# A change to a kernel

A Trainium2 kernel in raw Bass. Each change is traced through the code before it is run; then its result is given, and at the end why.

## The inputs

From the reference program:

~~~python
kernel_name = 'mk_decoder_postln_d1_seqx_r4_37e981'
~~~

The reference program's inputs, by name, type and shape:

~~~text
x: float32 [16, 128, 256]
ctx_512: float32 [16, 128, 128]
itok_BxS2xS_0_7: int32 [16, 128, 128]
L0_attn_W_q: float32 [512, 256]
L0_attn_W_k: float32 [512, 256]
L0_attn_W_v: float32 [256, 256]
L0_attn_W_alpha_w: float32 [512, 256]
L0_attn_W_alpha_b: float32 [512]
L0_attn_W_o: float32 [256, 256]
L0_xattn_proj_in: float32 [8, 512, 256]
L0_xattn_proj_out: float32 [8, 256, 512]
L0_ffn_w1_w: float32 [1024, 256]
L0_ffn_w1_s: float32 [1024]
L0_ffn_w2_w: float32 [1024, 256]
L0_ffn_w2_s: float32 [1024]
L0_ffn_h1_w: float32 [1024, 1024]
L0_ffn_h1_s: float32 [1024]
L0_ffn_h2_w: float32 [1024, 1024]
L0_ffn_h2_s: float32 [1024]
L0_ffn_w3_w: float32 [256, 1024]
L0_ffn_w3_s: float32 [256]
~~~

## The kernel

This version passes the check below. Parts that the changes do not touch are left out, as marked.

~~~python
import math
from contextlib import ExitStack
import numpy as np
import concourse.bass as bass
from concourse import mybir
F32 = mybir.dt.float32
F32R = mybir.dt.float32r
I32 = mybir.dt.int32
ALU = mybir.AluOpType
ACT = mybir.ActivationFunctionType
AX_X = mybir.AxisListType.X
RMAX = bass.bass_isa.ReduceOp.max
P = 128
B, S, D = 16, 128, 256
H, DH = 8, 64
HD = H * DH
E, DX = 8, 512
F = 1024
DC, XC, FC = D // P, DX // P, F // P
J = 4
G = B // J
N = J * S
WP = 3 * HD + D
WX = DC * DX + XC * D
WF = 2 * DC * F + 2 * FC * F + FC * D
PIECE = 512
LN_EPS = 1e-5
EPS = 1e-8
SCALE = 1.0 / math.sqrt(DH)
LOWEST = -3.0e38
IDLE = 12
VANISH = EPS * 2.0 ** -26
PIECES = WF // PIECE
assert S == P and B * H == P and WF % PIECE == 0 and PIECES == 2 * (2 * 8 + 6)
def decoder_kernel(nc, x, xT, wproj, wo, wv_rows, wo_rows, alpha_b, ctx, itok, wx, wffn, ffn_s, w3_s, out):
    with ExitStack() as stack:
        base = [16512]
        def region(nbytes):
            at = base[0]
            base[0] += nbytes
            return at
        def at(name, offset, shape, dt=F32):
            return nc.alloc_sbuf_tensor_at(name, [P, *shape], dt, offset=offset)
        def at_r(name, offset, shape):
            return at(name, offset, shape, F32R)
        def both(name, offset, shape):
            return at(name + "_r", offset, shape, F32R), at(name + "_f", offset, shape)
        def sem(name):
            return stack.enter_context(nc.semaphore(name))
        o_x, o_xh, o_xl = region(B * D * 4), region(B * D * 4), region(B * D * 4)
        o_w, o_ha, o_hb = region(WF * 4), region(2 * FC * N * 4), region(2 * FC * N * 4)
        x_tok = at("x_tok", o_x, [B, D])
        xT_hi = at_r("xT_hi", o_xh, [DC, B * S])
        xT_lo = at_r("xT_lo", o_xl, [DC, B * S])
        def small(name, shape, dt=F32):
            return at(name, region(-(-4 * math.prod(shape) // 32) * 32), shape, dt)
        gates, ident, scales, neq = small("gates", [B, E]), small("ident", [P]), small("scales", [4, FC]), small("neq", [PIECES])
        expert_no = small("expert_no", [E])
        bn, mv, var_eps = small("bn", [J, 6]), small("mv", [J, 2]), small("var_eps", [J])
        rstd, neghalf, rstd_again = small("rstd", [J]), small("neghalf", [J]), small("rstd_again", [J])
        extremes, extreme, products = small("extremes", [3]), small("extreme", [3]), small("products", [2])
        wide_col, wide_all = small("wide_col", [1]), small("wide_all", [1])
        c_tok = small("c_tok", [B])
        flag, wide_flag = small("flag", [1], I32), small("wide_flag", [1], I32)
        stage = small("stage", [2, PIECE])
        assert base[0] <= 229344
        xs_hi = at_r("xs_hi", o_xh, [B, DC, S])
        xs_lo, x0T = both("xs_lo", o_xl, [B, DC, S])
        wp_hi = at_r("wp_hi", o_w, [DC, WP])
        wp_lo, wp_raw = both("wp_lo", o_w + 14336, [DC, WP])
        wo_hi = at_r("wo_hi", o_w + 28672, [DC, D])
        wo_lo, wo_raw = both("wo_lo", o_w + 30720, [DC, D])
# ... lines 73 to 88 left out
        v_rows = at("v_rows", o_w + 32768, [B, D])
        r_now, v_now, n_now, raw_now, mx_now, sg_now, w_row = (
            at(n, o_w + 49152 + 1024 * i, [D]) for i, n in enumerate(
                ["r_now", "v_now", "n_now", "raw_now", "mx_now", "sg_now", "w_row"]))
        r_heads = at("r_heads", o_w + 57344, [H, D])
        w_scratch = at("w_scratch", o_ha, [B, D])
        wx_hi = at_r("wx_hi", o_hb, [2, WX])
        wx_lo, wx_raw = both("wx_lo", o_hb + 2 * WX * 4, [2, WX])
        hx_hi = at_r("hx_hi", o_ha, [2, XC, N])
        hx_lo = at_r("hx_lo", o_ha + 2 * XC * N * 4, [2, XC, N])
        wf_hi, wf_raw = both("wf_hi", o_w, [WF])
        xf_hi, xf_wide = both("xf_hi", o_xh, [DC, N])
        xf_lo = at_r("xf_lo", o_xh + 4096, [DC, N])
        s3_b = at("s3_b", o_xh + 8192, [D])
# ... lines 103 to 110 left out
        bank = [stack.enter_context(nc.psum_tensor(f"bank{i}", [P, 512], F32)) for i in range(8)]
        v_dram = nc.dram_tensor("v_dram", (B, S, D), F32, kind="Internal").ap()
        r_dram = nc.dram_tensor("r_dram", (P, S, D), F32, kind="Internal").ap()
# ... lines 114 to 185 left out
        s_xTlo_ok = sem("xTlo_ok")
        s_up_mm = sem("up_mm")
        s_relu_ok = sem("relu_ok")
        s_hlo_ok = sem("hlo_ok")
        s_down_mm = sem("down_mm")
        s_gated_ok = sem("gated_ok")
        s_wxhi_ok = sem("wxhi_ok")
        s_wxlo_ok = sem("wxlo_ok")
        s_stage_used = sem("stage_used")
        s_st_cmp = sem("st_cmp")
        s_wide_c = sem("wide_c")
        s_wide_a = sem("wide_a")
        s_wide_f = sem("wide_f")
# ... lines 199 to 201 left out
        s_f_ve = sem("f_ve")
        s_f_rstd = sem("f_rstd")
# ... lines 204 to 228 left out
        def groups(eng, body, *more):
            with eng.Fori(0, G - 1) as g:
                body(g, False, *more)
            body(G - 1, True, *more)
        def groups_behind(eng, body):
            body(0, True, False)
            with eng.Fori(1, G - 1) as g:
                body(g, False, False)
            body(G - 1, False, True)
        def steps(eng, step):
            with eng.Fori(0, G - 1) as g:
                step(g, True)
            step(G - 1, False)
        def pairs_of_experts(eng, body):
            with eng.Fori(1, E // 2 - 1) as p:
                body(p, False)
            body(E // 2 - 1, True)
        IN, OUT = slice(0, DC * DX), slice(DC * DX, WX)
        COLS = {"q": (0, HD), "k": (HD, HD), "a": (2 * HD, HD), "v": (3 * HD, D)}
        UBANK = [bank[i] for i in (1, 2, 6, 7)]
        def row_products_dma(sp_, rows, done):
            with sp_.Fori(0, D) as i:
                sp_.wait_ge(s_fall_row, done + i + 1)
                sp_.dma_start(w_row[:, :], rows[bass.ds(i, 1), :].rearrange("o d -> (o d)").partition_broadcast(P)
                              ).then_inc(s_fall_rowin, 16)
# ... lines 254 to 272 left out
        def row_products(dve, dst, src, done):
            dve.sem_inc(s_fall_row, 1)
            with dve.Fori(0, D) as i:
                dve.wait_ge(s_fall_rowin, (done + i) * 16 + 16)
                for b in range(B):
                    last = dve.scalar_tensor_tensor(out=w_scratch[:, b], in0=src[:, b], scalar=1.0, in1=w_row[:, :], op0=ALU.mult, op1=ALU.mult,
                                                    accum_out=dst[:, b, bass.ds(i, 1)])
                last.then_inc(s_fall_row, 1)
            dve.wait_ge(s_fall_row, done // D * (D + 1) + D + 1)
# ... lines 282 to 330 left out
            def load_first(e):
                for i, part in enumerate((IN, OUT)):
                    sp_.dma_start(wx_raw[:, e, part], wx[e, :, part]).then_inc(wx_in[e][i], 16)
# ... lines 334 to 359 left out
            def load_expert(e, expert, units):
                sp_.wait_ge(s_up_mm, units * XC)
                sp_.dma_start(wx_raw[:, e, IN], wx[bass.ds(expert, 1), :, IN].rearrange("e p w -> p (e w)")).then_inc(wx_in[e][0], 16)
                sp_.wait_ge(s_down_mm, (units + 2) * J)
                sp_.dma_start(wx_raw[:, e, OUT], wx[bass.ds(expert, 1), :, OUT].rearrange("e p w -> p (e w)")).then_inc(wx_in[e][1], 16)
            load_expert(0, 2, 7)
            def pair(p, last):
                for u in range(8):
                    if not last or u < 6:
                        for i in range(2):
                            n = ((p - 1) * 8 + u) * 2 + i
                            sp_.wait_ge(s_stage_used, n + 1)
                            sp_.dma_start(stage[:, i], wffn[:, bass.ds(n * PIECE, PIECE)]).then_inc(stage_in[i], 16)
                    if u == 0:
                        load_expert(1, p * 2 + 1, p * 8)
                    if u == 4 and not last:
                        load_expert(0, p * 2 + 2, p * 8 + 4)
# ... lines 377 to 394 left out
        def _(pool):
# ... lines 396 to 403 left out
            def low_half(t):
                pool.wait_ge(s_xs_hi_ok, t + 1)
                tile = lambda x_: x_[:, bass.ds(t, 1)].rearrange("p o c s -> p (o c) s")
                pool.tensor_tensor(tile(xs_lo), tile(x0T), tile(xs_hi).bitcast(F32), ALU.subtract).then_inc(s_xs_lo_ok, 1)
            def low_v(n, g, c):
                pool.wait_ge(s_vhi_ok, n + 1)
                cols = bass.ds(g * N, N)
                pool.tensor_tensor(vT_lo[:, c, cols], vp[:, c], vT_hi[:, c, cols].bitcast(F32), ALU.subtract).then_inc(s_vlo_ok, 1)
            for j in range(J):
                low_half(j)
            def project(g, first, last):
                for j in range(J):
# ... lines 416 to 430 left out
                    elif not first and not last:
                        quarter = (g - 1) * 2 + j // 3
                        pool.wait_ge(s_wxhi_ok, quarter + 1)
                        a = bass.ds(quarter * (WX // 4), WX // 4)
                        pool.tensor_tensor(wx_lo[:, 0, a], wx_raw[:, 0, a], wx_hi[:, 0, a].bitcast(F32), ALU.subtract).then_inc(s_wxlo_ok, 1)
            groups_behind(pool, project)
            def expert_low(e, n):
                for c in range(4):
                    pool.wait_ge(s_wxhi_ok, n * 4 + c + 1)
                    a = slice(c * WX // 4, (c + 1) * WX // 4)
                    pool.tensor_tensor(wx_lo[:, e, a], wx_raw[:, e, a], wx_hi[:, e, a].bitcast(F32), ALU.subtract).then_inc(s_wxlo_ok, 1)
            def root(g):
                pool.wait_ge(s_ve_ok, g)
                pool.tensor_tensor(rstd[:, :], var_eps[:, :], neghalf[:, :], ALU.pow).then_inc(s_rstd_ok, 1)
            pool.wait_ge(s_ve_first, 1)
            pool.tensor_tensor(rstd[:, :], var_eps[:, :], neghalf[:, :], ALU.pow).then_inc(s_rstd_ok, 1)
            pool.wait_ge(s_again, 1)
            pool.tensor_tensor(rstd_again[:, :], var_eps[:, :], neghalf[:, :], ALU.pow).then_inc(s_again_ok, 1)
            pool.wait_ge(s_xn_ok, J)
            expert_low(1, 1)
            def step(g, front):
                if front:
                    root(g + 1)
            steps(pool, step)
            expert_low(0, 2)
            def pair(p, last):
                expert_low(1, p * 2 + 1)
                if not last:
                    expert_low(0, p * 2 + 2)
            pairs_of_experts(pool, pair)
            def ln_rstd(sem_in, sem_out, n, a=slice(0, J)):
                pool.wait_ge(sem_in, n)
                pool.tensor_tensor(rstd[:, a], var_eps[:, a], neghalf[:, a], ALU.pow).then_inc(sem_out, 1)
            ln_rstd(s_f_ve, s_f_rstd, 1)
            pool.wait_ge(s_wide_c, 1)
            pool.partition_all_reduce(wide_all[:, :], wide_col[:, :], P, RMAX).then_inc(s_wide_a, 1)
            pool.wait_ge(s_wide_f, 1)
            wide = pool.value_load(wide_flag[0:1, 0:1], min_val=0, max_val=1)
            def ffn(g, last, exact):
                if not last:
                    ln_rstd(s_f_ve, s_f_rstd, g + 2)
                for part in range(3 if last else 1):
                    ln_rstd(s_e_ve, s_e_rstd, g + 1 + part, (slice(0, 2), slice(2, 3), slice(3, 4))[part] if last else slice(0, J))
# ... lines 474 to 480 left out
        def _(act):
# ... lines 482 to 486 left out
            def high_half(t):
                tile = lambda x_: x_[:, bass.ds(t, 1)].rearrange("p o c s -> p (o c) s")
                act.activation(tile(xs_hi), tile(x0T), ACT.Copy).then_inc(s_xs_hi_ok, 1)
            def high_v(n, g, c):
                act.wait_ge(s_v_out, n + 3)
                act.activation(vT_hi[:, c, bass.ds(g * N, N)], vp[:, c], ACT.Copy).then_inc(s_vhi_ok, 1)
                act.wait_ge(s_vsize_ok, n + 2)
                act.activation(v_size[:, :], vp[:, c], ACT.Abs, accum_out=v_sizes[:, bass.ds(n, 1)]).then_inc(s_vsize_ok, 1)
            for n, name in enumerate("aqkv"):
                c0, cn = COLS[name]
                act.wait_ge(wp_in[n], 16)
                act.activation(wp_hi[:, :, c0:c0 + cn], wp_raw[:, :, c0:c0 + cn], ACT.Copy).then_inc(s_wp_hi_ok, 1)
                if n == 0:
                    act.wait_ge(s_x0T_in, 16)
                    for j in range(J):
                        high_half(j)
            def absolute(t, r):
                act.wait_ge(s_al_out, t + 3)
                act.wait_ge(s_sp_ok, t + 1)
                act.activation(sp[:, r], al[:, r], ACT.Abs).then_inc(s_abs_ok, 1)
            def exponential(t, r):
                act.wait_ge(s_abs_ok, t + 1)
                act.activation(sp[:, r], sp[:, r], ACT.Exp, scale=-1.0).then_inc(s_exp_ok, 1)
            def logarithm(t, r):
                act.wait_ge(s_exp_ok, t + 1)
                act.activation(sp[:, r], sp[:, r], ACT.Ln, bias=1.0).then_inc(s_ln_ok, 1)
            def project(g, first, last):
                for j in range(J):
# ... lines 515 to 543 left out
                    elif not first and not last:
                        for part in wx_in[0]:
                            act.wait_ge(part, 16)
                        a = bass.ds(((g - 1) * 2 + j // 3) * (WX // 4), WX // 4)
                        act.activation(wx_hi[:, 0, a], wx_raw[:, 0, a], ACT.Copy).then_inc(s_wxhi_ok, 1)
                    if j == 0 and last:
                        act.wait_ge(s_wo_in, 16)
                        act.activation(wo_hi[:, :, :], wo_raw[:, :, :], ACT.Copy).then_inc(s_wo_hi_ok, 1)
            groups_behind(act, project)
            def expert_high(e, n, parts=range(4)):
                for c in parts:
                    if c % 2 == 0:
                        act.wait_ge(wx_in[e][c // 2], (n - e) * 8 + 16)
                    a = slice(c * WX // 4, (c + 1) * WX // 4)
                    act.activation(wx_hi[:, e, a], wx_raw[:, e, a], ACT.Copy).then_inc(s_wxhi_ok, 1)
            for t in range(J):
                act.wait_ge(s_u_mm, t + 1)
                act.activation(u_sb[:, t], UBANK[t % 4][:, 0:D], ACT.Copy).then_inc(s_u_out, 1)
            act.wait_ge(s_tab_d, 2)
            act.activation(decT[:, :], decT[:, :], ACT.Exp).then_inc(s_tab_exp, 1)
            act.activation(betT[:, :], betT[:, :], ACT.Exp).then_inc(s_tab_exp, 1)
            for t in range(J, B):
                act.wait_ge(s_u_mm, t + 1)
                act.activation(u_sb[:, t], UBANK[t % 4][:, 0:D], ACT.Copy).then_inc(s_u_out, 1)
            expert_high(1, 1)
            def halves_x(g):
                for j in range(J):
                    act.wait_ge(s_xT_mm, g * J + j + 1)
                    act.activation(xT_hi[:, :, bass.ds((g * J + j) * S, S)], bank[4 + j][:, 0:D].rearrange("p (c s) -> p c s", c=DC),
                                   ACT.Copy).then_inc(s_xThi_ok, 1)
            def relu(unit, place, c, b):
                act.wait_ge(s_up_mm, unit * XC + c + 1)
                act.wait_ge(s_down_mm, (unit + 1) * J)
                act.activation(hx_hi[:, place, c], bank[b][:, :], ACT.Relu).then_inc(s_relu_ok, 1)
            def step(g, front):
                for c in range(XC):
                    relu(g * 2 + 1, 1, c, c % 2)
                    if c == 1:
                        if front:
                            halves_x(g + 1)
                        else:
                            expert_high(0, 2, (0, 1))
                for c in range(XC):
                    relu(g * 2 + 2, 0, c, c % 2)
                    if c == 1 and not front:
                        expert_high(0, 2, (2, 3))
            halves_x(0)
            for c in range(XC):
                relu(0, 0, c, 4 + c)
            steps(act, step)
            def keep(n0):
                for j in range(J):
                    act.wait_ge(s_f_xn, n0 + j + 1)
                    act.activation(x_tok[:, bass.ds(n0 + j, 1)].rearrange("p o d -> p (o d)"), xn2[:, j], ACT.Copy).then_inc(s_f_keep, 1)
            def norm2_T(n0, exact, done=s_f_xhi):
                for j in range(J):
                    act.wait_ge(s_f_T, n0 + j + 1)
                    src = bank[4 + j][:, 0:D].rearrange("p (c s) -> p c s", c=DC)
                    dst = (xf_hi if exact else xf_wide)[:, :, j * S:j * S + S]
                    act.activation(dst, src, ACT.Copy).then_inc(done, 1)
            def pair(p, last):
                for u in range(8):
                    if u < 7 or not last:
                        for c in range(XC):
                            relu(p * 8 + u + 1, (u + 1) % 2, c, c % 2)
                    if u == 1:
                        expert_high(1, p * 2 + 1)
                    if u == 5 and not last:
                        expert_high(0, p * 2 + 2)
                    if u == 7 and last:
                        keep(0)
                        norm2_T(0, True)
            pairs_of_experts(act, pair)
            act.wait_ge(s_wide_f, 1)
            wide = act.value_load(wide_flag[0:1, 0:1], min_val=0, max_val=1)
            def high(count, m):
                act.wait_ge(s_f_hf, count + 1 + 4)
                act.activation(ha_hi[:, m], hf[:, m % 3], ACT.Copy).then_inc(s_f_hi, 1)
            def ffn(g, last, exact):
                for n in range(3 * FC):
                    layer, m = divmod(n, FC)
                    if exact and n == FC:
                        high(g * FC + FC - 1, FC - 1)
                    act.wait_ge(s_f_mm, (g * 3 * FC + n) + 1)
                    if layer == 0:
                        act.wait_ge(s_f_hf, g * FC + m + 3)
                        act.activation(silu[:, m % 2], bank[2 * (m % 4)][:, :], ACT.Silu, scale=scales[:, 0, m:m + 1]).then_inc(s_f_silu, 1)
                        if exact and m > 0:
                            high(g * FC + m - 1, m - 1)
                    else:
                        b = bank[m % 4]
                        if exact:
                            scale = scales[:, 1 + layer, m:m + 1]
                            act.activation([hb_hi, ha_hi][layer - 1][:, m], b[:, :], ACT.Gelu, scale=scale).then_inc(s_f_hi, 1)
                            act.wait_ge(s_f_lo, g * 3 * FC + n + 1)
                            act.activation(hf[:, n % 3], b[:, :], ACT.Gelu, scale=scale).then_inc(s_l_out, 1)
                        else:
                            dst = [hb_wide, ha_wide][layer - 1]
                            act.activation(dst[:, m], b[:, :], ACT.Gelu, scale=scales[:, 1 + layer, m:m + 1]).then_inc(s_l_out, 1)
                    if n == 2 * FC - 1 and not last:
                        keep((g + 1) * J)
                        norm2_T((g + 1) * J, exact)
# ... lines 646 to 654 left out
        def _(pe):
            def product(dst, pairs, inc=None):
                for n, (a, b) in enumerate(pairs):
                    mm = pe.matmul(dst, a, b, start=(n == 0), stop=(n == len(pairs) - 1))
                if inc is not None:
                    mm.then_inc(inc, 1)
                return mm
            def three(a_hi, a_lo, b_hi, b_lo):
                return [(a_hi, b_hi), (a_hi, b_lo), (a_lo, b_hi)]
            def values(g):
                pe.wait_ge(s_wp_lo_ok, 4)
                pe.wait_ge(s_xs_lo_ok, g * J + J)
                for o in range(DC):
                    pe.wait_ge(s_v_out, g * DC + o + 1)
                    a = slice(3 * HD + o * P, 3 * HD + o * P + P)
                    rows = slice(g * J, g * J + J)
                    product(bank[6 + o][:, :].rearrange("p (j s) -> p j s", j=J), [pair for c in range(DC) for pair in three(
                        wp_hi[:, c, a], wp_lo[:, c, a], xs_hi[:, rows, c], xs_lo[:, rows, c])], s_v_mm)
            def project(t, n):
                r = t % 2
                c0, cn = COLS["aqk"[n]]
                pe.wait_ge(s_xs_lo_ok, t + 1)
                pe.wait_ge(s_wp_lo_ok, n + 1)
                pe.wait_ge((s_al_out, s_q_out, s_k_out)[n], t + 1)
                product(bank[r * 3 + n][:, :], [pair for c in range(DC) for pair in three(
                    xs_hi[:, t, c], xs_lo[:, t, c], wp_hi[:, c, c0:c0 + cn], wp_lo[:, c, c0:c0 + cn])],
                    (s_a_mm, s_q_mm, s_k_mm)[n])
# ... lines 682 to 689 left out
            def output(t):
                pe.wait_ge(s_u_out, t + 1)
                pe.wait_ge(s_vlo_ok, t // J * DC + DC + 2)
                a = slice(t * S, t * S + S)
                product(UBANK[t % 4][:, 0:D], [pair for c in range(DC) for pair in three(
                    vT_hi[:, c, a], vT_lo[:, c, a], wo_hi[:, c], wo_lo[:, c])], s_u_mm)
# ... lines 696 to 712 left out
            for i in range(3):
                mm = pe.transpose(bank[3][0:1, (i + 1) * P:(i + 1) * P + P], extremes[:, i:i + 1], ident[:, :])
            mm.then_inc(s_extremes_T, 1)
            for t in range(2 * J + 2, 4 * J):
                output(t)
# ... lines 718 to 721 left out
            def turned(g):
                for j in range(J):
                    pe.wait_ge(s_xn_ok, g * J + j + 1)
                    pe.transpose(bank[4 + j][:, 0:P], x_tok[:, g * J + j, 0:P], ident[:, :])
                    pe.transpose(bank[4 + j][:, P:2 * P], x_tok[:, g * J + j, P:2 * P], ident[:, :]).then_inc(s_xT_mm, 1)
            def up(unit, e, g, c, expert, b):
                if c == 0:
                    pe.wait_ge(s_xTlo_ok, g * J + J)
                    pe.wait_ge(s_wxlo_ok, expert * 4 + 2)
                wi_hi = wx_hi[:, e, IN].rearrange("p (c d) -> p c d", c=DC)
                wi_lo = wx_lo[:, e, IN].rearrange("p (c d) -> p c d", c=DC)
                if b < 2:
                    pe.wait_ge(s_hlo_ok, unit * XC + c + 1)
                a, cols = slice(c * P, c * P + P), (slice(g * N, g * N + N) if isinstance(g, int) else bass.ds(g * N, N))
                product(bank[b][:, :], [pair for i in range(DC) for pair in three(
                    wi_hi[:, i, a], wi_lo[:, i, a], xT_hi[:, i, cols], xT_lo[:, i, cols])], s_up_mm)
            def down(unit, place, e, j, expert):
                wo_h = wx_hi[:, e, OUT].rearrange("p (c d) -> p c d", c=XC)
                wo_l = wx_lo[:, e, OUT].rearrange("p (c d) -> p c d", c=XC)
                if j == 0:
                    pe.wait_ge(s_wxlo_ok, expert * 4 + 4)
                pe.wait_ge(s_gated_ok, unit * J + j + 1)
                a = slice(j * S, j * S + S)
                for c in range(XC):
                    if j == 0:
                        pe.wait_ge(s_hlo_ok, unit * XC + c + 1 + 2)
                    for i, (x_, w_) in enumerate(three(hx_hi[:, place, c, a], hx_lo[:, place, c, a], wo_h[:, c], wo_l[:, c])):
                        mm = pe.matmul(bank[2 + j % 2][:, 0:D], x_, w_, start=(c == 0 and i == 0), stop=(c == XC - 1 and i == 2))
                mm.then_inc(s_down_mm, 1)
            pe.sem_inc(s_down_mm, 2 * J)
            turned(0)
            for c in range(XC):
                up(0, 0, 0, c, 0, 4 + c)
            for n in range(2 * G):
                for c in range(XC):
# ... lines 757 to 760 left out
                    down(n, n % 2, n % 2, c, n % 2)
            def norm2_T(n0):
                for j in range(J):
                    pe.wait_ge(s_f_xn, n0 + j + 1)
                    pe.transpose(bank[4 + j][:, 0:P], xn2[:, j, 0:P], ident[:, :])
                    pe.transpose(bank[4 + j][:, P:2 * P], xn2[:, j, P:2 * P], ident[:, :]).then_inc(s_f_T, 1)
            def pair(p, last):
                for u in range(8):
                    for c in range(XC):
                        if u == 7 and last and c == 2:
                            norm2_T(0)
                        if u < 7:
                            up(p * 8 + u + 1, (u + 1) // G, (u + 1) % G, c, p * 2 + (u + 1) // G, c % 2)
                        elif not last:
                            up(p * 8 + 8, 0, 0, c, p * 2 + 2, c % 2)
                        down(p * 8 + u, u % 2, u // G, c, p * 2 + u // G)
# ... lines 777 to 780 left out
            def ffn(g, last, exact):
                wf = wf_hi if exact else wf_raw
                x_parts = [xf_hi, xf_lo] if exact else [xf_wide]
                a_parts = [ha_hi, ha_lo] if exact else [ha_wide]
                b_parts = [hb_hi, hb_lo] if exact else [hb_wide]
                pe.wait_ge(s_f_xlo if exact else s_f_xhi, g * J + J)
                for m in range(FC):
                    r = 2 * (m % 4)
                    if m == 1:
                        pe.wait_ge(s_gated_ok, B * E + 2)
                    if m == 2:
                        pe.wait_ge(s_e_mul, g * J + 1)
                    for o, b in ((W1, r), (W2, r + 1)):
                        pe.wait_ge(s_f_hf, g * FC + m + 1)
                        mm = product(bank[b][:, :], [(wf[:, o + c * F + m * P:o + c * F + m * P + P], part[:, c])
                                                     for c in range(DC) for part in x_parts])
                    mm.then_inc(s_f_mm, 1)
                for layer, (o, parts) in enumerate(((H1, a_parts), (H2, b_parts))):
                    for m in range(FC):
                        n = (layer + 1) * FC + m
                        if m < 4:
                            pe.wait_ge(s_f_hf, g * FC + FC - 2 + 4) if layer == 0 else pe.wait_ge(s_l_out, (g * 2 + layer) * FC - 4 + m + 1)
                        else:
                            pe.wait_ge(s_l_out, (g * 2 + layer) * FC + m - 4 + 1)
                        for k in range(FC):
                            if m == 0:
                                if exact:
                                    pe.wait_ge(s_f_lo, g * 3 * FC + layer * FC + k + 4)
                                elif layer == 0:
                                    pe.wait_ge(s_f_hf, g * FC + k + 1 + 4)
                                else:
                                    pe.wait_ge(s_l_out, g * 2 * FC + k + 1)
                            for i, part in enumerate(parts):
                                mm = pe.matmul(bank[m % 4][:, :], wf[:, o + k * F + m * P:o + k * F + m * P + P], part[:, k],
                                               start=(k == 0 and i == 0), stop=(k == FC - 1 and i == len(parts) - 1))
                        mm.then_inc(s_f_mm, 1)
                    if layer == 0 and not last:
                        norm2_T((g + 1) * J)
                if not last:
                    pe.wait_ge(s_f_xlo if exact else s_f_xhi, (g + 2) * J)
                for pair in ((0, 1), (2,), (3,)) if last else ((0, 1), (2, 3)):
                    for k in range(FC):
                        if pair[0] == 0:
                            pe.wait_ge(s_f_lo, g * 3 * FC + 2 * FC + k + 4) if exact else pe.wait_ge(s_l_out, g * 2 * FC + FC + k + 1)
                        for j in pair:
                            a = slice(j * S, j * S + S)
                            for i, part in enumerate(a_parts):
                                mm = pe.matmul(bank[4 + j][:, 0:D], part[:, k, a], wf[:, W3 + k * D:W3 + k * D + D],
                                               start=(k == 0 and i == 0), stop=(k == FC - 1 and i == len(a_parts) - 1))
                            if k == FC - 1:
                                mm.then_inc(s_e_y, 1)
            with pe.If(wide < 1):
                groups(pe, ffn, True)
# ... lines 834 to 840 left out
        def _(dve):
# ... lines 842 to 853 left out
            def gate(b, e, scratch):
                dve.scalar_tensor_tensor(
                    out=scratch, in0=itok_sb[:, bass.ds(b, 1)].rearrange("p b k -> p (b k)"), scalar=expert_no[:, bass.ds(e, 1)],
                    in1=ctx_sb[:, bass.ds(b, 1)].rearrange("p b k -> p (b k)"), op0=ALU.is_equal, op1=ALU.mult,
                    accum_out=gates[:, bass.ds(b, 1), bass.ds(e, 1)].rearrange("p b e -> p (b e)"))
            def a_sum(t, r):
                dve.wait_ge(s_ln_ok, t + 1)
                dve.scalar_tensor_tensor(out=sp[:, r], in0=al[:, r], scalar=0.0, in1=sp[:, r], op0=ALU.max,
                                         op1=ALU.add).then_inc(s_sp_sum, 1)
                dve.wait_ge(s_sp_sum, t + 1)
                dve.tensor_reduce(a_tok[:, bass.ds(t, 1)].rearrange("p o h -> p (o h)"), sp[:, r].rearrange("p (h d) -> p h d", h=H),
                                  AX_X, ALU.add).then_inc(s_sp_ok, 1)
            def b_sum(t, r):
                dve.wait_ge(s_qk_ok, t + 3)
                dve.tensor_reduce(b_tok[:, bass.ds(t, 1)].rearrange("p o h -> p (o h)"), qk[:, r].rearrange("p (h d) -> p h d", h=H),
                                  AX_X, ALU.add).then_inc(s_b_red, 1)
            def take_v(n, c):
                dve.wait_ge(s_v_mm, n + 1)
                dve.wait_ge(s_v_out, n + 2)
                dve.tensor_scalar(sgn[:, :], bank[6 + c][:, :], 0.0, 2 * EPS, ALU.is_ge, ALU.mult).then_inc(s_sgn_ok, 1)
                dve.wait_ge(s_sgn_ok, n + 1)
                dve.wait_ge(s_vlo_ok, n + 1)
                dve.wait_ge(s_vsize_ok, n + 1)
                dve.scalar_tensor_tensor(out=vp[:, c], in0=sgn[:, :], scalar=EPS, in1=bank[6 + c][:, :],
                                         op0=ALU.subtract, op1=ALU.add).then_inc(s_v_out, 1)
# ... lines 879 to 911 left out
            def group_row(g, j):
                return x_tok[:, bass.ds(g * J + j, 1)].rearrange("p o d -> p (o d)")
            def norm_means(n0, stats, means, var):
                for j in range(J):
                    dve.wait_ge(stats, n0 + j + 1)
                    dve.sem_inc(s_bn_tick, 1)
                    dve.bn_aggr(mv[:, j], bn[:, j]).then_inc(means, 1)
                dve.wait_ge(means, n0 + J)
                dve.tensor_scalar(var_eps[:, :], mv[:, :, 1], LN_EPS, None, ALU.add).then_inc(var, 1)
            def residual(g, j, added, stats):
                row_sum(g, j, added)
                row_stats(g, j, added, stats)
            def row_sum(g, j, added):
                t = g * J + j
                dve.wait_ge(s_u_out, t + 1 + 4)
                dve.scalar_tensor_tensor(out=group_row(g, j), in0=u_sb[:, bass.ds(t, 1)].rearrange("p o d -> p (o d)"),
                                         scalar=c_tok[:, bass.ds(t, 1)], in1=group_row(g, j), op0=ALU.mult, op1=ALU.add).then_inc(added, 1)
            def row_stats(g, j, added, stats):
                t = g * J + j
                dve.wait_ge(added, t + 1)
                dve.sem_inc(s_bn_tick, 1)
                dve.bn_stats(bn[:, j], group_row(g, j)).then_inc(stats, 1)
            chain = [0]
            def link(instruction):
                instruction.then_inc(s_chain, 1)
                chain[0] += 1
                dve.wait_ge(s_chain, chain[0])
# ... lines 939 to 959 left out
            dve.wait_ge(s_vsize_ok, G * DC + 2)
            dve.tensor_reduce(extremes[:, 1:2], v_sizes[:, :], AX_X, ALU.max).then_inc(s_extremes_ok, 1)
            dve.wait_ge(s_B_T, 1)
            dve.tensor_reduce(c_tok[:, :], bank[0][:, P:2 * P].rearrange("p (b h) -> p b h", h=H), AX_X, ALU.add).then_inc(s_c_ok, 1)
            dve.wait_ge(s_c_ok, 1)
            dve.wait_ge(s_xtok_in, 16)
# ... lines 966 to 976 left out
            link(dve.tensor_scalar(products[0:1, 1:2], extreme[0:1, 2:3], VANISH, None, ALU.mult))
            dve.tensor_tensor(flag[0:1, :], products[0:1, 0:1], products[0:1, 1:2], ALU.is_gt).then_inc(s_flag_ok, 1)
            dve.wait_ge(s_flag_ok, 1)
            stepwise = dve.value_load(flag[0:1, 0:1], min_val=0, max_val=1)
            def rest():
                dve.sem_inc(s_hlo_ok, 2)
                dve.sem_inc(s_gated_ok, 2)
                dve.sem_inc(s_stage_used, 2)
                dve.sem_inc(s_f_hf, 4)
                dve.sem_inc(s_f_lo, 3)
                dve.sem_inc(s_e_mul, 1)
                def norm_apply(row, dst, g, root, normed):
                    dve.wait_ge(root, g + 1)
                    for j in range(J):
                        dve.tensor_scalar(dst(j), row(j), mv[:, j, 0:1], rstd[:, j:j + 1], ALU.subtract, ALU.mult).then_inc(normed, 1)
                def halves_x(g):
                    for j in range(J):
                        dve.wait_ge(s_xThi_ok, g * J + j + 1)
                        cols = bass.ds((g * J + j) * S, S)
                        dve.tensor_tensor(xT_lo[:, :, cols], bank[4 + j][:, 0:D].rearrange("p (c s) -> p c s", c=DC),
                                          xT_hi[:, :, cols].bitcast(F32), ALU.subtract).then_inc(s_xTlo_ok, 1)
                def low(unit, place, c, b):
                    dve.wait_ge(s_relu_ok, unit * XC + c + 1)
                    dve.scalar_tensor_tensor(out=hx_lo[:, place, c], in0=bank[b][:, :], scalar=0.0, in1=hx_hi[:, place, c].bitcast(F32),
                                             op0=ALU.max, op1=ALU.subtract).then_inc(s_hlo_ok, 1)
                def gated(unit, g, j, expert):
                    dve.wait_ge(s_down_mm, unit * J + j + 1 + 2 * J)
                    dve.wait_ge(s_gated_ok, unit * J + j + 1)
                    gate = gates[:, bass.ds(g * J + j, 1), bass.ds(expert, 1)].rearrange("p b e -> p (b e)")
                    dve.scalar_tensor_tensor(out=group_row(g, j), in0=bank[2 + j % 2][:, 0:D], scalar=gate, in1=group_row(g, j),
                                             op0=ALU.mult, op1=ALU.add).then_inc(s_gated_ok, 1)
                def rows_added(g, c):
                    residual(g, c, s_res_ok, s_bn_ok)
                    if c == XC - 1:
                        norm_means(g * J, s_bn_ok, s_mv_ok, s_ve_ok)
                def step(g, front, further):
                    for c in range(XC):
                        low(g * 2 + 1, 1, c, c % 2)
                        if c == 0 and front:
                            norm_apply(lambda j: group_row(g + 1, j), lambda j: group_row(g + 1, j), g + 1, s_rstd_ok, s_xn_ok)
                        if c == 2 and front:
                            halves_x(g + 1)
                        gated(g * 2, g, c, 0)
                        for e in range(2, 4):
                            gate(g * J + c, e, masked_late[:, c * 2 + e - 2])
                    for c in range(XC):
                        low(g * 2 + 2, 0, c, c % 2)
                        if further:
                            rows_added(g + 2, c)
                        gated(g * 2 + 1, g, c, 1)
                        if front:
                            for e in range(2):
                                gate((g + 1) * J + c, e, masked_late[:, c * 2 + e])
# ... lines 1030 to 1040 left out
                def take_piece(p, u, i):
                    n = ((p - 1) * 8 + u) * 2 + i
                    dve.wait_ge(stage_in[i], (n - i) * 8 + 16)
                    dve.tensor_copy(wf_hi[:, bass.ds(n * PIECE, PIECE)], stage[:, i]).then_inc(s_st_cmp, 1)
                    dve.wait_ge(s_st_cmp, n + 1)
                    dve.scalar_tensor_tensor(out=stage[:, i], in0=stage[:, i], scalar=1.0, in1=wf_hi[:, bass.ds(n * PIECE, PIECE)].bitcast(F32),
                                             op0=ALU.mult, op1=ALU.not_equal, accum_out=neq[:, bass.ds(n, 1)]).then_inc(s_stage_used, 1)
                def norm2_stats(n0):
                    for j in range(J):
                        dve.bn_stats(bn[:, j], x_tok[:, bass.ds(n0 + j, 1)].rearrange("p o d -> p (o d)")).then_inc(s_f_bn, 1)
                    norm_means(n0, s_f_bn, s_f_mv, s_f_ve)
                def norm2_apply(n0, g):
                    norm_apply(lambda j: x_tok[:, bass.ds(n0 + j, 1)].rearrange("p o d -> p (o d)"), lambda j: xn2[:, j], g, s_f_rstd, s_f_xn)
                def norm2_low(n0):
                    for j in range(J):
                        dve.wait_ge(s_f_xhi, n0 + j + 1)
                        src = bank[4 + j][:, 0:D].rearrange("p (c s) -> p c s", c=DC)
                        cols = slice(j * S, j * S + S)
                        dve.tensor_tensor(xf_lo[:, :, cols], src, xf_hi[:, :, cols].bitcast(F32), ALU.subtract).then_inc(s_f_xlo, 1)
                def pair(p, last):
                    for u in range(8):
                        for c in range(XC):
                            if u < 7 or not last:
                                low(p * 8 + u + 1, (u + 1) % 2, c, c % 2)
                            if u == 7 and c == 3 and last:
                                norm2_low(0)
                            gated(p * 8 + u, u % G, c, p * 2 + u // G)
                            if c < 2 and (not last or u < 6):
                                take_piece(p, u, c)
                            if not last:
                                gate(u * 2 + c // 2, p * 2 + 2 + c % 2, masked_late[:, c])
                        if u == 5 and last:
                            dve.wait_ge(s_stage_used, PIECES + 2)
                            dve.tensor_reduce(wide_col[:, :], neq[:, :], AX_X, ALU.max).then_inc(s_wide_c, 1)
                            norm2_stats(0)
                        if u == 6 and last:
                            norm2_apply(0, 0)
                            dve.wait_ge(s_wide_a, 1)
                            dve.tensor_scalar(wide_flag[:, :], wide_all[:, :], 0.0, None, ALU.is_gt).then_inc(s_wide_f, 1)
                pairs_of_experts(dve, pair)
                dve.wait_ge(s_gated_ok, B * E + 2)
                dve.wait_ge(s_wide_f, 1)
                wide = dve.value_load(wide_flag[0:1, 0:1], min_val=0, max_val=1)
                dve.wait_ge(s_s3_in, 16)
                dve.wait_ge(s_small_in, 16)
                def low_part(g, n):
                    layer, m = divmod(n, FC)
                    dve.wait_ge(s_f_hi, g * 3 * FC + n + 1)
                    dst, hi = [(ha_lo, ha_hi), (hb_lo, hb_hi), (ha_lo, ha_hi)][layer]
                    dve.tensor_tensor(dst[:, m], hf[:, n % 3], hi[:, m].bitcast(F32), ALU.subtract).then_inc(s_f_lo, 1)
                def ffn(g, last, exact):
# ... lines 1092 to 1114 left out
                    def summed(j):
                        t = g * J + j
                        dve.wait_ge(s_e_y, t + 1)
                        dve.tensor_tensor(y_s[:, j % 2], bank[4 + j][:, 0:D], s3_b[:, :], ALU.mult).then_inc(s_e_mul, 1)
                        dve.wait_ge(s_e_mul, t + 2)
                        row = x_tok[:, bass.ds(t, 1)].rearrange("p o d -> p (o d)")
                        dve.tensor_tensor(row, y_s[:, j % 2], row, ALU.add).then_inc(s_e_add, 1)
                        dve.wait_ge(s_e_add, t + 1)
                        dve.sem_inc(s_bn_tick, 1)
                        dve.bn_stats(bn[:, j], row).then_inc(s_e_bn, 1)
                    def means(part):
                        for j in part:
                            dve.wait_ge(s_e_bn, g * J + j + 1)
                            dve.sem_inc(s_bn_tick, 1)
                            dve.bn_aggr(mv[:, j], bn[:, j]).then_inc(s_e_mv, 1)
                        dve.wait_ge(s_e_mv, g * J + part[-1] + 1)
                        a = slice(part[0], part[-1] + 1)
                        dve.tensor_scalar(var_eps[:, a], mv[:, a, 1], LN_EPS, None, ALU.add).then_inc(s_e_ve, 1)
                    def scaled(part, n):
                        dve.wait_ge(s_e_rstd, n)
                        for j in part:
                            dve.tensor_scalar(group_row(g, j), group_row(g, j), mv[:, j, 0:1], rstd[:, j:j + 1], ALU.subtract, ALU.mult).then_inc(s_e_xo, 1)
# ... lines 1137 to 1172 left out
def tiled(w, chunks):
    return np.ascontiguousarray(np.asarray(w).T.reshape(chunks, P, -1).transpose(1, 0, 2))
# ... lines 1175 to 1193 left out
def kernel(**inputs):
    import concourse.bacc as bacc
    from concourse.bass_utils import run_bass_kernel_spmd
    nc = bacc.Bacc("TRN2", target_bir_lowering=False, num_devices=1)
    arrays, args = {}, []
    for name, array in laid_out(inputs).items():
        arrays[f"in_{name}"] = array
        args.append(nc.dram_tensor(f"in_{name}", array.shape, mybir.dt.from_np(array.dtype), kind="ExternalInput").ap())
    args.append(nc.dram_tensor("out_0", (B, S, D), F32, kind="ExternalOutput").ap())
    decoder_kernel(nc, *args)
    return run_bass_kernel_spmd(nc, [arrays], core_ids=[0]).results[0]["out_0"]
~~~

## The check

Each version is built for the chip and then run in the instruction-level simulator with its race detector on. The run must end, and the outputs must be finite and agree with the reference within bounds. A version can fail by a data race, a semaphore race, a deadlock, NaN or inf, wrong values, a read of memory that it has not written, or a refusal by the build. The simulator fills memory that was never written with NaN and refuses most reads of bytes that still belong to an earlier tile.

## Change 1, to the kernel above

~~~diff
--- before.py
+++ after.py
@@ -58,11 +58,13 @@
         expert_no = small("expert_no", [E])
         bn, mv, var_eps = small("bn", [J, 6]), small("mv", [J, 2]), small("var_eps", [J])
         rstd, neghalf, rstd_again = small("rstd", [J]), small("neghalf", [J]), small("rstd_again", [J])
-        extremes, extreme, products = small("extremes", [3]), small("extreme", [3]), small("products", [2])
+        extreme_all = small("extremes", [8])
+        extremes, extreme, products = extreme_all[:, 0:3], extreme_all[:, 3:6], extreme_all[:, 6:8]
         wide_col, wide_all = small("wide_col", [1]), small("wide_all", [1])
         c_tok = small("c_tok", [B])
         flag, wide_flag = small("flag", [1], I32), small("wide_flag", [1], I32)
         stage = small("stage", [2, PIECE])
+        right = small("right", [2, D])
         assert base[0] <= 229344
         xs_hi = at_r("xs_hi", o_xh, [B, DC, S])
         xs_lo, x0T = both("xs_lo", o_xl, [B, DC, S])
@@ -92,8 +94,9 @@
                 ["r_now", "v_now", "n_now", "raw_now", "mx_now", "sg_now", "w_row"]))
         r_heads = at("r_heads", o_w + 57344, [H, D])
         w_scratch = at("w_scratch", o_ha, [B, D])
-        wx_hi = at_r("wx_hi", o_hb, [2, WX])
-        wx_lo, wx_raw = both("wx_lo", o_hb + 2 * WX * 4, [2, WX])
+        wx_both = at_r("wx_both", o_hb, [2, 2, WX])
+        wx_hi, wx_lo = wx_both[:, 0], wx_both[:, 1]
+        wx_raw = at("wx_raw", o_hb + 2 * WX * 4, [2, WX])
         hx_hi = at_r("hx_hi", o_ha, [2, XC, N])
         hx_lo = at_r("hx_lo", o_ha + 2 * XC * N * 4, [2, XC, N])
         wf_hi, wf_raw = both("wf_hi", o_w, [WF])
@@ -189,6 +192,8 @@
         s_hlo_ok = sem("hlo_ok")
         s_down_mm = sem("down_mm")
         s_gated_ok = sem("gated_ok")
+        s_right_ok = sem("right_ok")
+        s_row_ok = sem("row_ok")
         s_wxhi_ok = sem("wxhi_ok")
         s_wxlo_ok = sem("wxlo_ok")
         s_stage_used = sem("stage_used")
@@ -434,8 +439,12 @@
                         a = bass.ds(quarter * (WX // 4), WX // 4)
                         pool.tensor_tensor(wx_lo[:, 0, a], wx_raw[:, 0, a], wx_hi[:, 0, a].bitcast(F32), ALU.subtract).then_inc(s_wxlo_ok, 1)
             groups_behind(pool, project)
-            def expert_low(e, n):
-                for c in range(4):
+            def right_added(unit, g, j):
+                pool.wait_ge(s_right_ok, unit * J + j + 3)
+                row = x_tok[:, g * J + j]
+                pool.tensor_tensor(row, right[:, j % 2], row, ALU.add).then_inc(s_row_ok, 1)
+            def expert_low(e, n, parts=range(4)):
+                for c in parts:
                     pool.wait_ge(s_wxhi_ok, n * 4 + c + 1)
                     a = slice(c * WX // 4, (c + 1) * WX // 4)
                     pool.tensor_tensor(wx_lo[:, e, a], wx_raw[:, e, a], wx_hi[:, e, a].bitcast(F32), ALU.subtract).then_inc(s_wxlo_ok, 1)
@@ -448,16 +457,31 @@
             pool.tensor_tensor(rstd_again[:, :], var_eps[:, :], neghalf[:, :], ALU.pow).then_inc(s_again_ok, 1)
             pool.wait_ge(s_xn_ok, J)
             expert_low(1, 1)
-            def step(g, front):
-                if front:
-                    root(g + 1)
-            steps(pool, step)
-            expert_low(0, 2)
+            def step(g, further, last):
+                for j in range(J):
+                    right_added(g * 2, g, j)
+                    if last and j == 1:
+                        expert_low(0, 2, (0, 1))
+                for j in range(J):
+                    if further and j == J - 1:
+                        root(g + 2)
+                    right_added(g * 2 + 1, g, j)
+                    if last and j == 1:
+                        expert_low(0, 2, (2, 3))
+            root(1)
+            for g in range(G - 1):
+                step(g, g < G - 2, False)
+            step(G - 1, False, True)
             def pair(p, last):
-                expert_low(1, p * 2 + 1)
-                if not last:
-                    expert_low(0, p * 2 + 2)
-            pairs_of_experts(pool, pair)
+                for u in range(8):
+                    for j in range(J):
+                        right_added(p * 8 + u, u % G, j)
+                        if u == 2:
+                            expert_low(1, p * 2 + 1, (j,))
+                        if u == 6 and not last:
+                            expert_low(0, p * 2 + 2, (j,))
+            for p in range(1, E // 2):
+                pair(p, p == E // 2 - 1)
             def ln_rstd(sem_in, sem_out, n, a=slice(0, J)):
                 pool.wait_ge(sem_in, n)
                 pool.tensor_tensor(rstd[:, a], var_eps[:, a], neghalf[:, a], ALU.pow).then_inc(sem_out, 1)
@@ -575,9 +599,15 @@
                 act.wait_ge(s_up_mm, unit * XC + c + 1)
                 act.wait_ge(s_down_mm, (unit + 1) * J)
                 act.activation(hx_hi[:, place, c], bank[b][:, :], ACT.Relu).then_inc(s_relu_ok, 1)
+            def right_half(unit, g, j, expert):
+                act.wait_ge(s_gated_ok, unit * J + j + 3)
+                act.wait_ge(s_row_ok, unit * J + j + 3)
+                gate = gates[:, bass.ds(g * J + j, 1), bass.ds(expert, 1)].rearrange("p b e -> p (b e)")
+                act.activation(right[:, j % 2], bank[2 + j % 2][:, D:2 * D], ACT.Copy, scale=gate).then_inc(s_right_ok, 1)
             def step(g, front):
                 for c in range(XC):
                     relu(g * 2 + 1, 1, c, c % 2)
+                    right_half(g * 2, g, c, 0)
                     if c == 1:
                         if front:
                             halves_x(g + 1)
@@ -585,11 +615,13 @@
                             expert_high(0, 2, (0, 1))
                 for c in range(XC):
                     relu(g * 2 + 2, 0, c, c % 2)
+                    right_half(g * 2 + 1, g, c, 1)
                     if c == 1 and not front:
                         expert_high(0, 2, (2, 3))
             halves_x(0)
             for c in range(XC):
                 relu(0, 0, c, 4 + c)
+            act.sem_inc(s_right_ok, 2)
             steps(act, step)
             def keep(n0):
                 for j in range(J):
@@ -603,9 +635,10 @@
                     act.activation(dst, src, ACT.Copy).then_inc(done, 1)
             def pair(p, last):
                 for u in range(8):
-                    if u < 7 or not last:
-                        for c in range(XC):
+                    for c in range(XC):
+                        if u < 7 or not last:
                             relu(p * 8 + u + 1, (u + 1) % 2, c, c % 2)
+                        right_half(p * 8 + u, u % G, c, p * 2 + u // G)
                     if u == 1:
                         expert_high(1, p * 2 + 1)
                     if u == 5 and not last:
@@ -737,16 +770,21 @@
                     wi_hi[:, i, a], wi_lo[:, i, a], xT_hi[:, i, cols], xT_lo[:, i, cols])], s_up_mm)
             def down(unit, place, e, j, expert):
                 wo_h = wx_hi[:, e, OUT].rearrange("p (c d) -> p c d", c=XC)
-                wo_l = wx_lo[:, e, OUT].rearrange("p (c d) -> p c d", c=XC)
+                wo_hl = wx_both[:, :, e, OUT].rearrange("p h (c d) -> p h c d", c=XC)
                 if j == 0:
                     pe.wait_ge(s_wxlo_ok, expert * 4 + 4)
                 pe.wait_ge(s_gated_ok, unit * J + j + 1)
+                pe.wait_ge(s_right_ok, unit * J + j + 1)
                 a = slice(j * S, j * S + S)
                 for c in range(XC):
                     if j == 0:
                         pe.wait_ge(s_hlo_ok, unit * XC + c + 1 + 2)
-                    for i, (x_, w_) in enumerate(three(hx_hi[:, place, c, a], hx_lo[:, place, c, a], wo_h[:, c], wo_l[:, c])):
-                        mm = pe.matmul(bank[2 + j % 2][:, 0:D], x_, w_, start=(c == 0 and i == 0), stop=(c == XC - 1 and i == 2))
+                    if c > 0:
+                        pe.matmul(bank[2 + j % 2][:, 0:D], hx_lo[:, place, c, a], wo_h[:, c], start=False, stop=False)
+                    mm = pe.matmul(bank[2 + j % 2][:, :].rearrange("p (h d) -> p h d", h=2), hx_hi[:, place, c, a], wo_hl[:, :, c],
+                                   start=(c == 0), stop=(c == XC - 1))
+                    if c == 0:
+                        pe.matmul(bank[2 + j % 2][:, 0:D], hx_lo[:, place, c, a], wo_h[:, c], start=False, stop=False)
                 mm.then_inc(s_down_mm, 1)
             pe.sem_inc(s_down_mm, 2 * J)
             turned(0)
@@ -788,6 +826,7 @@
                     r = 2 * (m % 4)
                     if m == 1:
                         pe.wait_ge(s_gated_ok, B * E + 2)
+                        pe.wait_ge(s_right_ok, B * E + 2)
                     if m == 2:
                         pe.wait_ge(s_e_mul, g * J + 1)
                     for o, b in ((W1, r), (W2, r + 1)):
@@ -981,6 +1020,7 @@
             def rest():
                 dve.sem_inc(s_hlo_ok, 2)
                 dve.sem_inc(s_gated_ok, 2)
+                dve.sem_inc(s_row_ok, 4)
                 dve.sem_inc(s_stage_used, 2)
                 dve.sem_inc(s_f_hf, 4)
                 dve.sem_inc(s_f_lo, 3)
@@ -1002,6 +1042,7 @@
                 def gated(unit, g, j, expert):
                     dve.wait_ge(s_down_mm, unit * J + j + 1 + 2 * J)
                     dve.wait_ge(s_gated_ok, unit * J + j + 1)
+                    dve.wait_ge(s_row_ok, unit * J + j + 1)
                     gate = gates[:, bass.ds(g * J + j, 1), bass.ds(expert, 1)].rearrange("p b e -> p (b e)")
                     dve.scalar_tensor_tensor(out=group_row(g, j), in0=bank[2 + j % 2][:, 0:D], scalar=gate, in1=group_row(g, j),
                                              op0=ALU.mult, op1=ALU.add).then_inc(s_gated_ok, 1)
@@ -1072,6 +1113,7 @@
                         if u == 5 and last:
                             dve.wait_ge(s_stage_used, PIECES + 2)
                             dve.tensor_reduce(wide_col[:, :], neq[:, :], AX_X, ALU.max).then_inc(s_wide_c, 1)
+                            dve.wait_ge(s_row_ok, 4 + (p * 8 + 5) * J)
                             norm2_stats(0)
                         if u == 6 and last:
                             norm2_apply(0, 0)
@@ -1079,6 +1121,7 @@
                             dve.tensor_scalar(wide_flag[:, :], wide_all[:, :], 0.0, None, ALU.is_gt).then_inc(s_wide_f, 1)
                 pairs_of_experts(dve, pair)
                 dve.wait_ge(s_gated_ok, B * E + 2)
+                dve.wait_ge(s_row_ok, B * E + 4)
                 dve.wait_ge(s_wide_f, 1)
                 wide = dve.value_load(wide_flag[0:1, 0:1], min_val=0, max_val=1)
                 dve.wait_ge(s_s3_in, 16)
~~~

### Trace

1. Hunks, in order.
 - `extremes`, `extreme`, `products` become slices of one 8-wide buffer; `right` [2, D] is new.
 - `wx_hi`, `wx_lo` become halves of `wx_both` at `o_hb`; `wx_raw` keeps its address.
 - Semaphores `s_right_ok`, `s_row_ok` are new.
 - Pool: `right_added`; `expert_low` takes `parts`; the step and pair loops are unrolled, `root` moves.
 - Act: `right_half` in step and pair; `act.sem_inc(s_right_ok, 2)`.
 - PE: `down` uses a 512-wide matmul over banks 2 and 3, with a new wait; `ffn` gains a wait.
 - DVE: `sem_inc(s_row_ok, 4)`, waits on `s_row_ok` in `gated`, before `norm2_stats` and before `wide`.

2. Does the space fit? 16512 + 3·16384 = 65664; + 90112 (WF) = 155776; + 2·32768 = 221312. Smalls: gates 512, ident 512, scales 128, neq 192, expert_no 32 give 222688. bn 96, mv 32, var_eps 32, three of 32 give 222944. The joined extremes 32, wide 64, c_tok 64, flags 64, stage 4096 give 227264. `right` 2048 gives 229312, against 229344. It fits by 32 bytes.

3. `wx_both`: WX = 2048, so 2·2·2048·4 = 32768 bytes, all of `o_hb`. `wx_both[:, 1]` starts 16384 bytes in, the same bytes as `wx_raw`, as `both` gave before. The contents therefore keep their writers.

4. Is the wide matmul legal and right? `wo_hl[:, :, c]` is [P, 2, 256], 512 moving columns; the output is one 2 KiB bank, the limit the Trainium skill's PSUM page gives. At c = 0 the wide matmul has `start=True` and comes first, clearing the whole bank; then `hx_lo·wo_h` adds on the left. For c > 0 the narrow one comes first and the wide one last, so `mm.then_inc` sits on the final matmul. Left holds hi·hi + lo·hi, right holds hi·lo. The arithmetic agrees with the old `three`.

5. Banks 2 and 3 with idx = unit·4 + j. `down` waits `s_gated_ok` ≥ idx+1 and `s_right_ok` ≥ idx+1; both start at 2, so idx−2, the last user of that bank, has been read on both sides. `right_half` waits `s_gated_ok` ≥ idx+3, so `gated` idx has finished and Act and DVE do not read the bank together. No conflict.

6. `right[:, j % 2]`: `right_half` idx waits `s_row_ok` ≥ idx+3; the seed is 4, so row idx−2 is done. `right_added` waits `s_right_ok` ≥ idx+3, which is right idx. The row itself: idx 0 waits `s_row_ok` ≥ 1 (seed); idx 4 (unit 1, group 0, row 0) waits 5, so Pool's addition for idx 0 has landed. In pairs the same row returns four units later. The ordering holds.

7. Do Pool's moved `root` calls stall? `root(1)` stands before the loop; step 0's `norm_apply(1)` can get its root. In step 0's second half, j = 3, `root(2)` waits `s_ve_ok` ≥ 2, which `rows_added(2, 3)` gives at c = 3 ahead of `gated(1, …, 3)`. Pool blocks there only on work that does not need row idx 7. It proceeds.

8. Last step, g = 3. Act after `right_half(6, 3, 1, 0)` runs `expert_high(0, 2, (0, 1))`, needing up units 0 to 6, all issued. Pool does `expert_low` parts 0 and 1 after `right_added(6, 3, 1)`, so `s_wxlo_ok` reaches 10, which `up(8, …)` waits for at n = 7. Parts 2 and 3 need downs of unit 6; `down` (6, 3) needs right (6, 1), done earlier. It closes.

9. Middle pair, p = 1. Act does `expert_high(1, 3)` at u = 1; Pool does part j at u = 2 after `right_added(10, 2, j)`. PE wants 14 on `s_wxlo_ok` at u = 3, c = 0; part 1 needs only gated (10, 1). At u = 6 the same shape serves expert 4, wanted at u = 7. No cycle.

10. Last pair, p = 3, u = 7. Here the relu is skipped and Act's order is: `right_half(31, 3, c, 7)` for c = 0, 1, 2, 3, then `keep(0)`, then `norm2_T(0, True)`. Before the change the c loop was skipped whole in this case, so `keep` and `norm2_T` followed directly after u = 6. Does DVE depend on Act's `norm2_T` before it feeds `right_half` for c = 3?

11. DVE at u = 7: c = 0, 1, 2 run `gated`. At c = 3, `if u == 7 and c == 3 and last: norm2_low(0)` comes first, and only then `gated(p * 8 + u, u % G, c, …)`. `norm2_low` opens with `dve.wait_ge(s_f_xhi, n0 + j + 1)`, that is ≥ 1.

12. Who raises `s_f_xhi`? Act's `norm2_T`, by `done=s_f_xhi`. The seeds printed in `rest` (`s_hlo_ok`, `s_gated_ok`, `s_row_ok`, `s_stage_used`, `s_f_hf`, `s_f_lo`, `s_e_mul`) do not include it. PE's `wait_ge(… s_f_xhi, g * J + J)` also counts from zero, so no seed is expected. The calls in Act's `ffn` come later in Act's order.

13. Act's `right_half(31, 3, 3, 7)`: idx = 31·4 + 3 = 127, `act.wait_ge(s_gated_ok, 130)`. The seed 2 plus `gated` idx 0 to 126 make 129; the 130th is exactly `gated` idx 127, which DVE has not issued. DVE's other waits agree that 130 is the final count (`B * E + 2`). So Act waits on DVE's `gated` c = 3, and DVE waits on Act's `norm2_T`. ScalarE and VectorE run strict FIFO queues in the Trainium skill's account, so neither can reach past its wait.

14. Can PE or Pool break it? PE's `norm2_T(0)` only fills banks 4 to 7; `down(31, …, 3)` needs right 125, available. Pool stops at `right_added(31, 3, 3)`, waiting `s_right_ok` ≥ 130. None of them raises `s_f_xhi` or `s_gated_ok`. The cycle stands on every schedule and does not depend on the data or on `wide`.

15. Remaining places. The new wait before `norm2_stats`, `s_row_ok` ≥ 4 + 29·4 = 120, means rows through idx 115 (units up to 28), covering group 0's last unit 28; Pool can reach it. `right_half`'s Copy with a [P, 1] scale reads `gates`, an ordinary ScalarE operand. Parts of `ffn` and `project` are left out and do not decide this.

16. Forecast: no earlier race or refusal appears; steps 10 to 14 give a certain circular wait between Act and DVE at the end of the last expert pair, so the run should stop there without finishing.

Verdict before the run: it deadlocks (chance of passing: 3 in 100).

### Result

The version deadlocked.

~~~text
DeadlockException: Deadlock detected!
simulate(): machine quiescent with 34 timeline(s) still parked — deadlock:
  core 0 I-1064: parked on SemWait { wait: SyncWait { sync_type: semaphore, id: 178, ant_name: Some("right_ok"), wait_mode: sem_ge_imm, wait_value: Some(127), wait_reg: None }, receive_overhead_ns: 35 }
  core 0 I-2497: parked on SemWait { wait: SyncWait { sync_type: semaphore, id: 177, ant_name: Some("gated_ok"), wait_mode: sem_ge_imm, wait_value: Some(127), wait_reg: None }, receive_overhead_ns: 4 }
  core 0 I-499: parked on SemWait { wait: SyncWait { sync_type: semaphore, id: 186, ant_name: Some("wide_f"), wait_mode: sem_ge_imm, wait_value: Some(1), wait_reg: None }, receive_overhead_ns: 0 }
  core 0 I-5781: parked on SemWait { wait: SyncWait { sync_type: semaphore, id: 192, ant_name: Some("f_xn"), wait_mode: sem_ge_imm, wait_value: Some(1), wait_reg: None }, receive_overhead_ns: 29 }
[cut]
~~~

## Trying a fix

The message stops three rows before the `gated_ok` 130 of step 13. After unit 30, `gated_ok` and `right_ok` both stand at 2 + 124 = 126. The waits for 127 fit Act's `right_half` and Pool's `right_added` for index 124; `f_xn` fits PE's `norm2_T(0)`; the `wide_f` line's engine is not printed. DVE's own line is likely cut: at the end of `u == 6`, `norm2_apply(0, 0)` waits for `s_f_rstd`, then for `s_wide_a`. Pool raises both only after its unrolled pairs, which now hold `right_added` for unit 31. Those additions need DVE's unit 31: a cycle. Pool must raise both before unit 31; after unit 29 their inputs need nothing later from Pool. The cycle of steps 10 to 14 waits behind, so `norm2_low(0)` goes behind the last `gated`.

~~~diff
--- before.py
+++ after.py
@@ -481,12 +481,13 @@
                         if u == 6 and not last:
                             expert_low(0, p * 2 + 2, (j,))
-            for p in range(1, E // 2):
-                pair(p, p == E // 2 - 1)
+                    if u == 5 and last:
+                        ln_rstd(s_f_ve, s_f_rstd, 1)
+                        pool.wait_ge(s_wide_c, 1)
+                        pool.partition_all_reduce(wide_all[:, :], wide_col[:, :], P, RMAX).then_inc(s_wide_a, 1)
             def ln_rstd(sem_in, sem_out, n, a=slice(0, J)):
                 pool.wait_ge(sem_in, n)
                 pool.tensor_tensor(rstd[:, a], var_eps[:, a], neghalf[:, a], ALU.pow).then_inc(sem_out, 1)
-            ln_rstd(s_f_ve, s_f_rstd, 1)
-            pool.wait_ge(s_wide_c, 1)
-            pool.partition_all_reduce(wide_all[:, :], wide_col[:, :], P, RMAX).then_inc(s_wide_a, 1)
+            for p in range(1, E // 2):
+                pair(p, p == E // 2 - 1)
             pool.wait_ge(s_wide_f, 1)
             wide = pool.value_load(wide_flag[0:1, 0:1], min_val=0, max_val=1)
@@ -1104,7 +1105,7 @@
                             if u < 7 or not last:
                                 low(p * 8 + u + 1, (u + 1) % 2, c, c % 2)
+                            gated(p * 8 + u, u % G, c, p * 2 + u // G)
                             if u == 7 and c == 3 and last:
                                 norm2_low(0)
-                            gated(p * 8 + u, u % G, c, p * 2 + u // G)
                             if c < 2 and (not last or u < 6):
                                 take_piece(p, u, c)
~~~

Pool now serves the root and the reduction after `right_added` for index 119. DVE's inputs to them need only `s_row_ok` 120, which Pool has by then reached, so DVE passes `norm2_apply`. The final `gated` gives Act its 130th `s_gated_ok` before DVE waits for `s_f_xhi`. No count or space changes. The main risk is a race or wrong value in the final phase, which this run never reached, or a conflict with left-out lines. Chance of passing: 86 in 100.

The patched version passed the check.

The run confirms that the two moves together end the deadlock; the patched version was not run on a chip. The patch cures the fault and keeps the split halves. It gives up the chance for `norm2_low(0)` to run ahead of the last `gated`. The second move was not tested alone. "DVE's inputs to them need only `s_row_ok` 120" is too narrow: DVE also waits for `s_stage_used` ≥ `PIECES + 2`, that is 46.

## Why change 1 failed

An engine's instructions behind a blocked wait cannot release that wait, so whatever another engine needs before the last rows has to be issued ahead of the waits for those rows. The rule comes from the code's order, with strict FIFO queues from the Trainium skill's TensorE page. In the starting kernel Pool's pair loop held only `expert_low`, so Pool reached `ln_rstd` with no wait for the last units' rows.

A chip would hang too, since nothing outside the cycle raises these counts.

The trace in hindsight. The forecast was right, but by a later cycle than the one reported. Steps 10 to 14 decided it; their Act and DVE cycle is in the code and the patched version lacks it, but the first run stopped earlier.

Step 11, "c = 0, 1, 2 run `gated`": DVE never leaves `norm2_apply` at u = 6. Step 14, "Pool stops at `right_added(31, 3, 3)`, waiting `s_right_ok` ≥ 130": it stops at j = 0, waiting for 127. Step 14, "PE's `norm2_T(0)` only fills banks 4 to 7": it first waits for `s_f_xn` ≥ 1, which never comes. Step 14, "`down(31, …, 3)` needs right 125, available": Act is stopped at `right_half` 124, so right 125 is never made. Step 16, "between Act and DVE": the first cycle includes Pool.

Step 7 leans on left-out lines for `s_ve_ok` reaching 1.

To carry over. When per-row waits are added to an engine's loop, list what that engine issues after the loop, and check whether another engine needs it before feeding the loop's last rows.
